# A change to a kernel

A Trainium2 kernel in raw Bass. Each change is traced through the code before it is run; then its result is given, and at the end why.

## The inputs

From the reference program:

~~~python
kernel_name = 'mk_adj_preln_d2_adj_r2_7ee320'
~~~

The reference program's inputs, by name, type and shape:

~~~text
x: float32 [8192, 128]
adj: float32 [8192, 8192]
L0_gnn_W: float32 [128, 128]
L0_gnn_b: float32 [128]
L1_gnn_gcn_w: float32 [128, 128]
L1_gnn_gcn_b: float32 [128]
L1_gnn_ln_g: float32 [128]
L1_gnn_ln_b: float32 [128]
L1_gnn_w_in: float32 [128, 512]
L1_gnn_conv_w: float32 [256, 4]
L1_gnn_conv_b: float32 [256]
L1_gnn_w_xp: float32 [256, 40]
L1_gnn_w_dt: float32 [8, 256]
L1_gnn_b_dt: float32 [256]
L1_gnn_A_log: float32 [256, 16]
L1_gnn_D_skip: float32 [256]
L1_gnn_w_out: float32 [256, 128]
~~~

## The kernel

This version passes the check below. Parts that the changes do not touch are left out, as marked.

~~~python
from contextlib import ExitStack
import concourse.bass as bass
from concourse import mybir
P = 128
N = 8192
F = 128
DI = 256
DS = 16
RANK = 8
HALVES = DI // P
# ... lines 11 to 25 stand in the diff
KP = 3 * NBC
KD = KP + RANK
CONV = 4
# ... lines 29 to 35 stand in the diff
def pass_a_order(i):
    lower, upper = list(range(BPS * i)), list(range(BPS * (i + 1), NB))
    total, products = len(lower) + len(upper), len(lower)
    return [(lower if (n + 1) * products // total > n * products // total else upper).pop(0) for n in range(total)]
# ... lines 40 to 45 stand in the diff
    loads += [("C", i, s) for i in range(NS) for s in range(BPS * (i + 1))]
    load_at = {key: q for q, key in enumerate(loads)}
    adds_at, blocks_at = {}, {}
    adds = blocks = 0
    for i in range(NS):
        for n, s in enumerate(pass_a_order(i)):
            adds += n > 0
            adds_at[load_at["A", i, s]] = adds + (n == 0)
            if s < BPS * i:
                blocks += 1
                blocks_at[load_at["A", i, s]] = blocks
# ... lines 57 to 76 stand in the diff
        if n == 5 and 0 <= k - 1 < NCH:
# ... lines 78 to 82 left out
    misc_at = {key: m for m, key in enumerate(misc)}
    with ExitStack() as ctx:
        def sb(name, shape, dt=F32):
            return ctx.enter_context(nc.sbuf_tensor(name, shape, dt))
        def sem(name):
            return ctx.enter_context(nc.semaphore(name))
        ring = sb("ring", [P, RING, BLOCK])
# ... lines 90 to 103 stand in the diff
        top[0] = after_xs
        s0 = work(STRIP)
        pre = work(STRIP)
        x1 = [work(STRIP) for _ in range(2)]
        l1_stage = work(STRIP)
        top[0] = 0
        def work2(*dims):
            size = 1
            for d in dims:
                size *= d
            v = work(size)
# ... lines 115 to 122 stand in the diff
        cv = work2(HALVES, T)
        u = [work2(HALVES, T) for _ in range(2)]
        sz = [work2(HALVES, T) for _ in range(2)]
        bcv = work2(T)
        dt = [work2(HALVES, T) for _ in range(2)]
        w = [work2(HALVES, T) for _ in range(2)]
# ... lines 129 to 135 stand in the diff
        ident = sb("ident", [P, P])
        pick = sb("pick", [KP, NBC], BF16)
        ones = sb("ones", [P, 1])
        w0t_sb = sb("w0t_sb", [P, F])
        b0_sb = sb("b0_sb", [P, F])
        gw_sb = sb("gw_sb", [P, F])
        gb_sb = sb("gb_sb", [P, F])
        ln_sb = sb("ln_sb", [P, 2])
        w_in_sb = sb("w_in_sb", [P, 2 * DI])
        conv_sb = sb("conv_sb", [P, HALVES, CONV])
        cols_sb = sb("cols_sb", [P, 3, HALVES])
# ... lines 147 to 151 left out
        dcol = sb("dcol", [P, N // P])
# ... lines 153 to 158 left out
        ps = ctx.enter_context(nc.psum_tensor("ps", [P, 8, MM], F32))
        acc0 = [ps[:, 0:2, :], ps[:, 2:4, :]]
        ps_deg = ps[:, 4, 0:TPS]
        acc1 = ps[:, 4:6, :]
        ps_w = ps[:, 6:8, :]
# ... lines 164 to 171 stand in the diff
        xs_in = [sem(f"xs_in{i}") for i in range(2)]
# ... lines 173 to 176 left out
        blocks_done = sem("blocks_done")
        diag_done = sem("diag_done")
# ... lines 179 to 182 left out
        normed = sem("normed")
        h0_ready = sem("h0_ready")
        part_ready = sem("part_ready")
        layer0_sum = sem("layer0_sum")
        s0_ready = sem("s0_ready")
        w_done = sem("w_done")
        x1_ready = sem("x1_ready")
# ... lines 190 to 196 stand in the diff
        act_step = sem("act_step")
        conv_done = sem("conv_done")
        u_ready = sem("u_ready")
        sz_ready = sem("sz_ready")
        parts_ready = sem("parts_ready")
        ex_ready = sem("ex_ready")
        w1_ready = sem("w1_ready")
# ... lines 204 to 211 stand in the diff
        state_saved = sem("state_saved")
        mult_done = sem("mult_done")
# ... lines 214 to 222 left out
        def tile_of(h, t):
            return h[:, t * F:(t + 1) * F]
        def rows(v, n):
# ... lines 226 to 231 stand in the diff
            (ident[:, :], ident_in), (w0t_sb[:, :], w0t), (b0_sb[:, :], b0.to_broadcast([P, F])),
            (gw_sb[:, :], gcn_w), (gb_sb[:, :], gcn_b.to_broadcast([P, F])),
            (ln_sb[:, 0:1], ln_g), (ln_sb[:, 1:2], ln_b), (w_in_sb[:, :], w_in),
# ... lines 235 to 240 left out
        def _(sp):
            def load(q):
                _, i, s = loads[q]
                old = q - RING
                if old >= 0:
                    if old in adds_at:
# ... lines 247 to 252 stand in the diff
                for s in pass_a_order(i):
                    load(load_at["A", i, s])
                for b in range(BPS):
                    if i:
                        sp.wait_ge(adds_done, adds_per_strip * i)
# ... lines 258 to 266 stand in the diff
            nc.gpsimd.memset(minus_half[:, :], -0.5).then_inc(consts_done, 1)
# ... lines 268 to 278 left out
            for g in range(FIRST_SLOT, LAST_SLOT):
# ... lines 280 to 282 left out
                if 0 <= k < NCH:
                    buf = hs[g % HSB]
# ... lines 285 to 292 stand in the diff
                        even = hs[(g - 1) % HSB]
                        nc.gpsimd.tensor_tensor(even, even, buf, ALU.add).then_inc(pair_done, 1)
        @block.vector
        def _(dve):
            steps = [0]
            def step(ins):
                steps[0] += 1
                ins.then_inc(dve_step, 1)
                dve.wait_ge(dve_step, steps[0])
            powers = [0]
            def norm_stats(tiles):
                n = len(tiles)
                for t, v in enumerate(tiles):
                    ins = nc.vector.bn_stats(stats[:, t, :], v)
                step(ins)
                for t in range(n):
                    ins = nc.vector.bn_aggr(mv[:, t, :], stats[:, t, :])
                step(ins)
                powers[0] += 1
                nc.vector.tensor_scalar(base[:, 0:n], mv[:, 0:n, 1], LN_EPS, None, ALU.add).then_inc(base_ready, 1)
            def norm_bias(n):
                dve.wait_ge(pow_done, powers[0])
                nc.vector.scalar_tensor_tensor(nmr[:, 0:n], mv[:, 0:n, 0], -1.0, rstd[:, 0:n],
                                               ALU.mult, ALU.mult).then_inc(norm_ready, 1)
# ... lines 317 to 325 left out
            for i in range(NS):
                order = [("ring", load_at["A", i, s]) for s in pass_a_order(i)] + [("diag", b) for b in range(BPS)]
                def arrived(where):
                    kind, q = where
                    if kind == "ring":
                        dve.wait_ge(ring_in[q % RING], 16 * (q // RING + 1))
                        return ring[:, q % RING, :]
                    dve.wait_ge(diag_in[q], 16 * (i + 1))
                    return diag[:, q, :]
# ... lines 335 to 355 left out
                nc.vector.tensor_copy(deg, rstd[:, :]).then_inc(norm_ready, 1)
                dve.wait_ge(norm_ready, powers[0])
# ... lines 358 to 386 stand in the diff
                if 0 <= k < NCH:
                    if n == 0:
                        dve.wait_ge(dt_ready, 2 * (k + 1))
                    dve.wait_ge(b_ready, g + 1)
# ... lines 391 to 396 left out
                    if k:
                        dve.wait_ge(state_saved, g - DS + 1)
                    if g // 2 >= HSB // 2:
                        dve.wait_ge(nsum_done, g // 2 - HSB // 2 + 1)
# ... lines 401 to 415 stand in the diff
                        dve.wait_ge(misc_full, misc_at["out", qk - 1] + 1)
                    for h in range(HALVES):
                        ins = nc.vector.scalar_tensor_tensor(yg[:, h, :], u[qk % 2][:, h, :], cols_sb[:, 2, h:h + 1],
                                                             y_ps[:, h, :], ALU.mult, ALU.add)
                    ins.then_inc(y_free, 1)
                    dve.wait_ge(y_free, qk + 1)
                    nc.vector.tensor_tensor(yg, yg, sz[qk % 2], ALU.mult).then_inc(yg_ready, 1)
                if n == 4 and pk < NCH:
# ... lines 424 to 430 stand in the diff
                    dve.wait_ge(normed, NORM_C + pk)
                    norm_stats([gbuf[:, t, :] for t in range(CT)])
                if n == 5 and pk < NCH:
                    norm_bias(CT)
# ... lines 435 to 441 stand in the diff
                    xc = xcp[pk % 2][:, h, :]
                    if pk:
# ... lines 444 to 451 left out
                    for tap in range(1, CONV):
                        ins = nc.vector.scalar_tensor_tensor(acc, xc[:, 1 + tap:1 + tap + T],
# ... lines 454 to 457 left out
                if n == 12 and pk < NCH:
# ... lines 459 to 464 stand in the diff
                    step(ins)
                    third = slice(2 * NBC, 3 * NBC)
                    step(nc.vector.tensor_tensor(bcv[third, :], bcv[third, :], pb[third, :], ALU.subtract))
                    nc.vector.tensor_copy(pb[third, :], bcv[third, :]).then_inc(parts_ready, 1)
# ... lines 469 to 482 left out
        def _(pe):
            def arrived(q):
                pe.wait_ge(ring_in[q % RING], 16 * (q // RING + 1))
                return ring[:, q % RING, :]
            def product(acc, h, s, blk, start, stop, todo=None):
                for a in range(JT):
                    for c in range(STRIP // MM):
                        last = nc.tensor.matmul(acc[:, c, :], tile_of(h, JT * s + a),
                                                blk[:, a * STRIP + c * MM:a * STRIP + (c + 1) * MM],
# ... lines 492 to 507 stand in the diff
                for t in range(TPS):
                    for a in range(JT):
                        last = nc.tensor.matmul(ps_deg[:, t:t + 1],
# ... lines 511 to 526 stand in the diff
                    src = s0
                for t in range(TPS):
                    last = nc.tensor.matmul(ps_w[:, t // CT, t % CT * F:(t % CT + 1) * F],
                                            src[:, t * P:(t + 1) * P], w0t_sb[:, :], start=True, stop=True)
# ... lines 531 to 566 stand in the diff
                    q = load_at["C", i, s]
                    blk = arrived(q) if (a, c) == (0, 0) else ring[:, q % RING, :]
                    if (s, a, c) == (0, 0, 0):
                        pe.wait_ge(normed, NORM_C)
# ... lines 571 to 575 left out
                    if (a, c) == (JT - 1, STRIP // MM - 1):
# ... lines 577 to 584 stand in the diff
                pk, qk = k + 1, k - 1
                if 0 <= g + 1 < NCH * DS:
# ... lines 587 to 589 left out
                        pe.wait_ge(dbu_done, g)
# ... lines 591 to 600 stand in the diff
                    first = G % (DS // 2) == 0
                    if first and G:
                        pe.wait_ge(y_free, G // (DS // 2))
# ... lines 604 to 608 left out
                    last.then_inc(nsum_done, 1)
# ... lines 610 to 624 stand in the diff
                                                    wo_sb[:, h, :], start=h == 0, stop=h == HALVES - 1)
                    last.then_inc(misc_full, 1)
# ... lines 627 to 645 stand in the diff
                        last.then_inc(misc_full, 1)
# ... lines 647 to 653 stand in the diff
        @block.scalar
        def _(act):
            for dst, src in weight_loads:
                act.dma_start(dst, src).then_inc(weights_in, 16)
            def load_xs(n, i):
                act.dma_start(xs[n % 2], x[:, i * STRIP:(i + 1) * STRIP]).then_inc(xs_in[n % 2], 16)
            def normalise(src, dst, n, func):
                for t in range(n):
                    last = nc.scalar.activation(dst[t], src[t], func, bias=nmr[:, t:t + 1], scale=rstd[:, t:t + 1])
                last.then_inc(normed, 1)
            load_xs(0, 0)
            load_xs(1, 1)
            act.wait_ge(weights_in, 16 * n_weights)
# ... lines 667 to 673 stand in the diff
                          [tile_of(h0, i * TPS + t) for t in range(TPS)], TPS, ACT.Relu)
                act.wait_ge(normed, i + 1)
                m = i + 2
                load_xs(m, m if m < NS else 2 * NS - 1 - m)
# ... lines 678 to 691 stand in the diff
                normalise([tile_of(x1[n % 2], t) for t in range(TPS)],
                          [tile_of(h1, i * TPS + t) for t in range(TPS)], TPS, ACT.Relu)
# ... lines 694 to 701 stand in the diff
                act.wait_ge(x1_out[b], 16 * NS // 2)
            act.wait_ge(l1_out, 16 * (NS - 1))
            act.wait_ge(w_done, NS)
            act.wait_ge(normed, NORM_C)
            for g in range(FIRST_SLOT, LAST_SLOT):
                k, n = divmod(g, DS)
# ... lines 708 to 717 stand in the diff
                        act.wait_ge(scan_done, 2 * g)
                    for h in range(HALVES):
# ... lines 720 to 738 stand in the diff
                        act.wait_ge(norm_ready, 3 * NS + pk + 1)
# ... lines 740 to 764 stand in the diff
                        act.wait_ge(act_step, pk + 1)
                        nc.scalar.activation(ex, ex, ACT.Exp, scale=-1.0).then_inc(ex_ready, 1)
                    if n == 13:
                        act.wait_ge(w1_ready, pk + 1)
                        nc.scalar.activation(w1, w1, ACT.Ln).then_inc(log_ready, 1)
                if n == 6 and 0 <= qk < NCH:
                    act.wait_ge(misc_free, misc_at["out", qk] + 1)
                    act.dma_start(rows(out[:, qk * T:(qk + 1) * T], CT), x1t[qk % 2]).then_inc(out_done[qk % 2], 16)
            for b in range(2):
                act.wait_ge(out_done[b], 16 * NCH // 2)
# ... lines 775 to 814 left out
~~~

## The check

Each version is built for the chip and then run in the instruction-level simulator with its race detector on. The run must end, and the outputs must be finite and agree with the reference within bounds. A version can fail by a data race, a semaphore race, a deadlock, NaN or inf, wrong values, a read of memory that it has not written, or a refusal by the build. The simulator fills memory that was never written with NaN and refuses most reads of bytes that still belong to an earlier tile.

## Change 1, to the kernel above

~~~diff
--- before.py
+++ after.py
@@ -11,15 +11,16 @@
 STRIP = 1024
 NS = N // STRIP
 TPS = STRIP // P
-BJ = 512
+BJ = 256
 JT = BJ // P
 NB = N // BJ
 BPS = STRIP // BJ
 BLOCK = JT * STRIP
 MM = 512
-RING = 4
+RING = 7
 T = 512
 NCH = N // T
+ARENA = 26 * STRIP
 CPS = STRIP // T
 CT = T // P
 NBC = 2 * DS
@@ -29,7 +30,9 @@
 LN_EPS = 1e-5
 DEG_EPS = 1e-9
 HSB = 4
+AHEAD = 4
 F32 = mybir.dt.float32
+F32R = mybir.dt.float32r
 BF16 = mybir.dt.bfloat16
 ALU = mybir.AluOpType
 ACT = mybir.ActivationFunctionType
@@ -40,6 +43,8 @@
 def build(nc, adj, x, w0t, b0, gcn_w, gcn_b, ln_g, ln_b, w_in, conv_w, conv_b, w_x, w_dt, b_dt, a_log, d_skip,
           w_out, ident_in, out):
     x1_dram = nc.dram_tensor("x1_scratch", (P, N // P * F), F32, kind="Internal").ap()
+    lower0_dram = nc.dram_tensor("lower0_scratch", (P, N), F32, kind="Internal").ap()
+    c_dram = nc.dram_tensor("c_scratch", (NCH, DS * T), F32, kind="Internal").ap()
     upper1_dram = nc.dram_tensor("upper1_scratch", (P, N), F32, kind="Internal").ap()
     loads = [("A", i, s) for i in range(NS) for s in pass_a_order(i)]
     loads += [("B", i, s) for i in reversed(range(NS)) for s in reversed(range(BPS * (i + 1), NB))]
@@ -57,20 +62,32 @@
         adds += BPS
     adds_per_strip = NB - 1
     assert adds == NS * adds_per_strip
+    pieces_at = {}
+    pieces = 0
     for q, (phase, _, _) in enumerate(loads):
-        if phase != "A":
+        if phase == "B":
+            pieces += JT
+            pieces_at[q] = pieces
+        if phase == "C":
             blocks += 1
             blocks_at[q] = blocks
     FIRST_SLOT, LAST_SLOT = -DS, NCH * DS + 8
-    products = {g: [] for g in range(FIRST_SLOT - 1, LAST_SLOT)}
-    for i in range(NS):
-        mms = [(i, s, a, h) for s in range(BPS * (i + 1)) for a in range(JT) for h in range(STRIP // MM)]
-        if i == 0:
-            products[FIRST_SLOT - 1] += mms
-            continue
-        start, end = DS * (CPS * i - 3) + 4, DS * (CPS * i - 1) + 2
-        for n, mm in enumerate(mms):
-            products[start + n * (end - start) // len(mms)].append(mm)
+    slots = list(range(FIRST_SLOT - 1, LAST_SLOT))
+    products = {g: [] for g in slots}
+    mms = [[(i, s, a, c) for s in range(BPS * (i + 1)) for a in range(JT) for c in range(STRIP // MM)]
+           for i in range(NS)]
+    products[FIRST_SLOT - 1] = mms[0]
+    handover = {0: FIRST_SLOT + 2}
+    start, end = FIRST_SLOT + 2, DS * (CPS * (NS - 1) - 1) + 2
+    total, n = sum(len(m) for m in mms[1:]), 0
+    for i in range(1, NS):
+        for mm in mms[i]:
+            products[start + n * (end - start) // total].append(mm)
+            n += 1
+        handover[i] = min(start + n * (end - start) // total + 1, end)
+        assert handover[i] <= DS * (CPS * i - 1) + 2
+        assert i < 2 or handover[i] > DS * (CPS * (i - 1) - 2) + 4
+    block_end = {load_at["C", i, s]: g for g in slots for i, s, _, _ in products[g]}
     misc = []
     for g in range(FIRST_SLOT, LAST_SLOT):
         k, n = divmod(g, DS)
@@ -90,14 +107,18 @@
         diag_h1 = sb("diag_h1", [P, BPS * BLOCK])
         diag = diag_h1[:, :].rearrange("p (b c) -> p b c", b=BPS)
         h1 = diag_h1[:, 0:N]
-        arena = sb("arena", [P, 3 * N])
+        arena_offset = nc.sbuf_base
+        arena = sb("arena", [P, ARENA])
         h0 = arena[:, 0:N]
-        part = arena[:, N:2 * N]
-        top = [2 * N]
+        adj_parts = nc.alloc_sbuf_tensor_at("adj_parts", [P, 2, 2, STRIP], F32R, offset=arena_offset + 4 * N)
+        h_parts = nc.alloc_sbuf_tensor_at("h_parts", [P, 2, 2, 2, JT * F], F32R,
+                                          offset=arena_offset + 4 * (N + 4 * STRIP))
+        top = [N + 4 * STRIP + 8 * JT * F]
         def work(cols):
             top[0] += cols
-            assert top[0] <= 3 * N
+            assert top[0] <= ARENA
             return arena[:, top[0] - cols:top[0]]
+        l0_sums = [work(STRIP) for _ in range(2)]
         xs = [work(STRIP) for _ in range(2)]
         after_xs = top[0]
         rowacc = work(BLOCK)
@@ -115,8 +136,7 @@
             if len(dims) == 2:
                 v = v.rearrange("p (a b) -> p a b", a=dims[0])
             return v
-        s1 = work2(STRIP)
-        l1_part = s1
+        s1 = [work2(STRIP) for _ in range(2)]
         gbuf = work2(CT, F)
         h_t = work2(T)
         xcp = [work2(HALVES, T + CONV) for _ in range(2)]
@@ -129,7 +149,7 @@
         da = [work2(HALVES, T) for _ in range(2)]
         dbu = work2(HALVES, T)
         hs = [work2(HALVES, T) for _ in range(HSB)]
-        csb = [work2(T) for _ in range(2)]
+        csb = [work2(2, T) for _ in range(2)]
         yg = work2(HALVES, T)
         x1t = [work2(CT, F) for _ in range(2)]
         parts = [sb(f"parts{i}", [KP, T], BF16) for i in range(2)]
@@ -164,8 +184,7 @@
         acc_c = ps[:, 2:4, :]
         y_ps = ps[:, 0:2, :]
         b_ps = [ps[:, 4, :], ps[:, 5, :]]
-        c_ps = ps[:, 6, :]
-        m_ps = ps[:, 7, :]
+        misc_ps = [ps[:, 6, :], ps[:, 7, :]]
         weights_in = sem("weights_in")
         ring_in = [sem(f"ring_in{i}") for i in range(RING)]
         diag_in = [sem(f"diag_in{i}") for i in range(BPS)]
@@ -190,7 +209,14 @@
         x1_out = [sem(f"x1_out{i}") for i in range(2)]
         l1_staged = sem("l1_staged")
         l1_out = sem("l1_out")
-        l1_back = sem("l1_back")
+        l1_back = [sem(f"l1_back{i}") for i in range(2)]
+        l0_out = [sem(f"l0_out{i}") for i in range(2)]
+        l0_back = [sem(f"l0_back{i}") for i in range(2)]
+        hi_ready = sem("hi_ready")
+        lo_ready = sem("lo_ready")
+        h_hi_ready = sem("h_hi_ready")
+        h_lo_ready = sem("h_lo_ready")
+        pieces_done = sem("pieces_done")
         s1_ready = sem("s1_ready")
         misc_full = sem("misc_full")
         misc_free = sem("misc_free")
@@ -204,8 +230,8 @@
         log_ready = sem("log_ready")
         dt_ready = sem("dt_ready")
         b_ready = sem("b_ready")
-        c_ready = sem("c_ready")
-        c_copied = sem("c_copied")
+        c_out = sem("c_out")
+        c_in = [sem(f"c_in{i}") for i in range(2)]
         da_ready = sem("da_ready")
         dbu_done = sem("dbu_done")
         scan_done = sem("scan_done")
@@ -226,6 +252,8 @@
             return v.rearrange("p (t f) -> p t f", t=n)
         def halves(v):
             return v.rearrange("p (h c) -> p h c", c=MM)
+        def misc_of(kind, k):
+            return misc_ps[misc_at[kind, k] % 2]
         def evacuated(eng, kind, k):
             eng.wait_ge(misc_free, misc_at[kind, k] + 1)
         weight_loads = [
@@ -247,6 +275,8 @@
                         sp.wait_ge(adds_done, adds_at[old])
                     if old in blocks_at:
                         sp.wait_ge(blocks_done, blocks_at[old])
+                    if old in pieces_at:
+                        sp.wait_ge(lo_ready, pieces_at[old])
                     sp.wait_ge(ring_in[q % RING], 16 * (q // RING))
                 sp.dma_start(ring[:, q % RING, :], adj[s, i]).then_inc(ring_in[q % RING], 16)
             for i in range(NS):
@@ -258,9 +288,24 @@
                         sp.wait_ge(diag_done, i)
                         sp.wait_ge(diag_in[b], 16 * i)
                     sp.dma_start(diag[:, b, :], adj[BPS * i + b, i]).then_inc(diag_in[b], 16)
-            for q, (phase, _, _) in enumerate(loads):
-                if phase != "A":
+            first_c = load_at["C", 0, 0]
+            for q in range(load_at["B", NS - 2, NB - 1], first_c):
+                load(q)
+            q = first_c
+            for g in slots:
+                pair = (g + 2) // 2
+                if g % 2 == 0 and 0 <= pair < NCH * DS // 2:
+                    k, n = divmod(2 * pair, DS)
+                    sp.wait_ge(c_out, 16 * (k + 1))
+                    if pair >= 2:
+                        sp.wait_ge(mult_done, 2 * pair - 2)
+                        sp.wait_ge(c_in[pair % 2], 16 * (pair // 2))
+                    sp.dma_start(csb[pair % 2], c_dram[k:k + 1, n * T:(n + 2) * T].rearrange("a (n t) -> a n t", n=2)
+                                 .to_broadcast([P, 2, T])).then_inc(c_in[pair % 2], 16)
+                while q < len(loads) and block_end.get(q - RING, g) <= g:
                     load(q)
+                    q += 1
+            assert q == len(loads)
         @block.gpsimd
         def _(pool):
             nc.gpsimd.memset(ones[:, :], 1.0).then_inc(consts_done, 1)
@@ -285,8 +330,8 @@
                     pool.wait_ge(scan_done, 2 * (g + 1))
                     nc.gpsimd.tensor_copy(state[:, :, n:n + 1], buf[:, :, T - 1:T]).then_inc(state_saved, 1)
                     pool.wait_ge(state_saved, g + 1)
-                    pool.wait_ge(c_copied, g + 1)
-                    nc.gpsimd.tensor_tensor(buf, buf, csb[g % 2].unsqueeze(1).to_broadcast([P, HALVES, T]),
+                    pool.wait_ge(c_in[g // 2 % 2], 16 * (g // 4 + 1))
+                    nc.gpsimd.tensor_tensor(buf, buf, csb[g // 2 % 2][:, g % 2:g % 2 + 1, :].to_broadcast([P, HALVES, T]),
                                             ALU.mult).then_inc(mult_done, 1)
                     if n % 2:
                         pool.wait_ge(mult_done, g + 1)
@@ -358,29 +403,60 @@
                 hv = rows(h0[:, i * STRIP:(i + 1) * STRIP], TPS)
                 nc.vector.tensor_tensor(hv, hv, deg.unsqueeze(2).to_broadcast([P, TPS, F]),
                                         ALU.mult).then_inc(h0_ready, 1)
-            for n, i in enumerate(reversed(range(NS))):
-                mine = part[:, i * STRIP:(i + 1) * STRIP]
-                if n == 0:
-                    dve.wait_ge(part_ready, NS)
-                else:
+            def low_part(r, q, a):
+                buf, blk = r % 2, r // JT
+                if a == 0:
+                    s = loads[q][2]
+                    dve.wait_ge(h_hi_ready, 2 * (blk + 1))
+                    for layer, h in enumerate((h0, h1)):
+                        nc.vector.tensor_tensor(h_parts[:, blk % 2, layer, 1, :],
+                                                h[:, JT * s * F:JT * (s + 1) * F],
+                                                h_parts[:, blk % 2, layer, 0, :].bitcast(F32), ALU.subtract)\
+                            .then_inc(h_lo_ready, 1)
+                dve.wait_ge(hi_ready, r + 1)
+                nc.vector.tensor_tensor(adj_parts[:, buf, 1, :], ring[:, q % RING, a * STRIP:(a + 1) * STRIP],
+                                        adj_parts[:, buf, 0, :].bitcast(F32), ALU.subtract).then_inc(lo_ready, 1)
+            def complete(n, stage):
+                i = NS - 1 - n
+                if stage == 0 and n:
                     dve.wait_ge(layer0_sum, n)
+                    dve.wait_ge(l0_back[n % 2], 16 * (n // 2 + 1))
                     dve.wait_ge(w_done, n)
-                    nc.vector.tensor_tensor(halves(s0), acc0[i % 2], halves(mine), ALU.add).then_inc(s0_ready, 1)
-                dve.wait_ge(w_done, n + 1)
-                deg = dcol[:, i * TPS:(i + 1) * TPS].unsqueeze(2).to_broadcast([P, TPS, F])
-                pv = rows(pre, TPS)
-                step(nc.vector.tensor_tensor(pv, ps_w.rearrange("p b (t f) -> p (b t) f", f=F), deg, ALU.mult))
-                step(nc.vector.tensor_tensor(pv, pv, b0_sb[:, :].unsqueeze(1).to_broadcast([P, TPS, F]), ALU.add))
-                dve.wait_ge(xs_in[n % 2], 16 * (NS // 2 + n // 2 + 1))
-                if n >= 2:
-                    dve.wait_ge(x1_out[n % 2], 16 * (n // 2))
-                if n:
-                    dve.wait_ge(normed, NS + n)
-                nc.vector.scalar_tensor_tensor(x1[n % 2], pre, 0.0, xs[n % 2], ALU.max, ALU.add)\
-                    .then_inc(x1_ready, 1)
-                dve.wait_ge(x1_ready, n + 1)
-                norm_stats([tile_of(x1[n % 2], t) for t in range(TPS)])
-                norm_bias(TPS)
+                    nc.vector.tensor_tensor(halves(s0), acc0[i % 2], halves(l0_sums[n % 2]), ALU.add)\
+                        .then_inc(s0_ready, 1)
+                if stage == 1:
+                    dve.wait_ge(w_done, n + 1)
+                    deg = dcol[:, i * TPS:(i + 1) * TPS].unsqueeze(2).to_broadcast([P, TPS, F])
+                    pv = rows(pre, TPS)
+                    step(nc.vector.tensor_tensor(pv, ps_w.rearrange("p b (t f) -> p (b t) f", f=F), deg, ALU.mult))
+                    step(nc.vector.tensor_tensor(pv, pv, b0_sb[:, :].unsqueeze(1).to_broadcast([P, TPS, F]),
+                                                 ALU.add))
+                    dve.wait_ge(xs_in[n % 2], 16 * (NS // 2 + n // 2 + 1))
+                    if n >= 2:
+                        dve.wait_ge(x1_out[n % 2], 16 * (n // 2))
+                    if n:
+                        dve.wait_ge(normed, NS + n)
+                    nc.vector.scalar_tensor_tensor(x1[n % 2], pre, 0.0, xs[n % 2], ALU.max, ALU.add)\
+                        .then_inc(x1_ready, 1)
+                    dve.wait_ge(x1_ready, n + 1)
+                if stage == 3:
+                    norm_stats([tile_of(x1[n % 2], t) for t in range(TPS)])
+                if stage == 4:
+                    norm_bias(TPS)
+            for stage in range(5):
+                complete(0, stage)
+            r = 0
+            for n, i in enumerate(reversed(range(NS - 1))):
+                strip_pieces = [(load_at["B", i, s], a) for s in reversed(range(BPS * (i + 1), NB)) for a in range(JT)]
+                for m, (q, a) in enumerate(strip_pieces):
+                    if r >= 2:
+                        dve.wait_ge(pieces_done, r - 1)
+                    low_part(r, q, a)
+                    r += 1
+                    if n:
+                        complete(n, m)
+            for stage in range(5):
+                complete(NS - 1, stage)
             for g in range(FIRST_SLOT, LAST_SLOT):
                 k, n = divmod(g, DS)
                 pk, qk = k + 1, k - 1
@@ -401,15 +477,17 @@
                     for h in range(HALVES):
                         nc.vector.tensor_tensor_scan(hs[g % HSB][:, h, :], da[g % 2][:, h, :], dbu[:, h, :],
                                                      state[:, h, n:n + 1], ALU.mult, ALU.add).then_inc(scan_done, 1)
-                if n == 2 and pk < NCH and pk % CPS == 0:
-                    i = pk // CPS
+                for i in range(NS):
+                    if handover[i] != g:
+                        continue
                     dve.wait_ge(blocks_done, blocks_at[load_at["C", i, BPS * (i + 1) - 1]])
                     if i < NS - 1:
-                        dve.wait_ge(l1_back, 16 * (i + 1))
-                        nc.vector.tensor_tensor(halves(s1), acc_c, halves(l1_part), ALU.add).then_inc(s1_ready, 1)
+                        dve.wait_ge(l1_back[i % 2], 16 * (i // 2 + 1))
+                        nc.vector.tensor_tensor(halves(s1[i % 2]), acc_c, halves(s1[i % 2]), ALU.add)\
+                            .then_inc(s1_ready, 1)
                     else:
-                        dve.wait_ge(misc_full, misc_at["gcn", pk - 1] + 1)
-                        nc.vector.tensor_copy(halves(s1), acc_c).then_inc(s1_ready, 1)
+                        dve.wait_ge(misc_full, misc_at["gcn", CPS * (i - 1) - 1] + 1)
+                        nc.vector.tensor_copy(halves(s1[i % 2]), acc_c).then_inc(s1_ready, 1)
                 if n == 3 and 0 <= qk < NCH:
                     dve.wait_ge(nsum_done, DS // 2 * (qk + 1))
                     if qk:
@@ -424,7 +502,7 @@
                     dve.wait_ge(misc_full, misc_at["gcn", pk] + 1)
                     if pk:
                         dve.wait_ge(misc_full, misc_at["tr", pk - 1] + 1)
-                    nc.vector.tensor_tensor(gbuf, rows(m_ps, CT), gb_sb[:, :].unsqueeze(1).to_broadcast([P, CT, F]),
+                    nc.vector.tensor_tensor(gbuf, rows(misc_of("gcn", pk), CT), gb_sb[:, :].unsqueeze(1).to_broadcast([P, CT, F]),
                                             ALU.add).then_inc(misc_free, 1)
                     dve.wait_ge(misc_free, misc_at["gcn", pk] + 1)
                     step(nc.vector.tensor_scalar(gbuf, gbuf, 0.0, None, ALU.max))
@@ -435,7 +513,7 @@
                 if n == 5 and 0 <= qk < NCH:
                     dve.wait_ge(misc_full, misc_at["out", qk] + 1)
                     dve.wait_ge(x1t_in[qk % 2], 16 * (qk // 2 + 1))
-                    nc.vector.tensor_tensor(x1t[qk % 2], rows(m_ps, CT), x1t[qk % 2], ALU.add)\
+                    nc.vector.tensor_tensor(x1t[qk % 2], rows(misc_of("out", qk), CT), x1t[qk % 2], ALU.add)\
                         .then_inc(misc_free, 1)
                 if n in (8, 9) and pk < NCH:
                     h = n - 8
@@ -459,6 +537,7 @@
                     pb = parts[pk % 2]
                     evacuated(dve, "dbc", pk)
                     step(nc.vector.tensor_copy(pb[:, :], bcv[0:KP, :]))
+                    dve.wait_ge(c_out, 16 * (pk + 1))
                     step(nc.vector.tensor_tensor(bcv[0:KP, :], bcv[0:KP, :], pb[:, :], ALU.subtract))
                     for r in (1, 2):
                         ins = nc.vector.tensor_copy(pb[r * NBC:(r + 1) * NBC, :], bcv[r * NBC:(r + 1) * NBC, :])
@@ -492,16 +571,22 @@
                                                 start=start and a == 0, stop=stop and a == JT - 1)
                 return last
             pe.wait_ge(consts_done, 3)
+            def diagonal(i):
+                pe.wait_ge(h0_ready, i + 1)
+                for b in range(BPS):
+                    pe.wait_ge(diag_in[b], 16 * (i + 1))
+                    last = product(acc0[i % 2], h0, BPS * i + b, diag[:, b, :], i == 0 and b == 0, b == BPS - 1)
+                last.then_inc(diag_done, 1)
             for i in range(NS):
+                lower = [s for s in pass_a_order(i) if s < BPS * i]
                 if i >= 2:
                     pe.wait_ge(part_ready, i - 1)
-                first = True
-                for s in pass_a_order(i):
-                    if s < BPS * i:
-                        pe.wait_ge(h0_ready, s // BPS + 1)
-                        product(acc0[i % 2], h0, s, arrived(load_at["A", i, s]), first, False)\
-                            .then_inc(blocks_done, 1)
-                        first = False
+                for n, s in enumerate(lower):
+                    if n == min(AHEAD, len(lower) - BPS):
+                        diagonal(i - 1)
+                    pe.wait_ge(h0_ready, s // BPS + 1)
+                    product(acc0[i % 2], h0, s, arrived(load_at["A", i, s]), n == 0, False)\
+                        .then_inc(blocks_done, 1)
                 pe.wait_ge(adds_done, adds_per_strip * (i + 1))
                 if i:
                     pe.wait_ge(h0_ready, i)
@@ -511,16 +596,11 @@
                                                 rowacc[:, a * STRIP + t * P:a * STRIP + (t + 1) * P], ones[:, :],
                                                 start=a == 0, stop=a == JT - 1)
                 last.then_inc(fold_done, 1)
-                pe.wait_ge(h0_ready, i + 1)
-                for b in range(BPS):
-                    pe.wait_ge(diag_in[b], 16 * (i + 1))
-                    last = product(acc0[i % 2], h0, BPS * i + b, diag[:, b, :], first, b == BPS - 1)
-                    first = False
-                last.then_inc(diag_done, 1)
+            diagonal(NS - 1)
             def through_w(n, i):
                 if n == 0:
-                    pe.wait_ge(part_ready, NS)
-                    src = part[:, i * STRIP:(i + 1) * STRIP]
+                    pe.wait_ge(l0_back[0], 16)
+                    src = l0_sums[0]
                 else:
                     pe.wait_ge(s0_ready, n)
                     pe.wait_ge(x1_ready, n)
@@ -531,36 +611,37 @@
                 last.then_inc(w_done, 1)
             pe.wait_ge(weights_in, 16 * n_weights)
             through_w(0, NS - 1)
+            def split_product(acc, r, a, layer, start, stop):
+                buf, blk = r % 2, r // JT
+                for adj_part, h_part in ((0, 0), (0, 1), (1, 0)):
+                    if adj_part:
+                        pe.wait_ge(lo_ready, r + 1)
+                    for c in range(STRIP // MM):
+                        last = nc.tensor.matmul(
+                            acc[:, c, :], h_parts[:, blk % 2, layer, h_part, a * F:(a + 1) * F],
+                            adj_parts[:, buf, adj_part, c * MM:(c + 1) * MM],
+                            start=start and (adj_part, h_part) == (0, 0), stop=stop and adj_part == 1)
+                return last
+            r = 0
             for n, i in enumerate(reversed(range(NS - 1))):
-                blocks = list(reversed(range(BPS * (i + 1), NB)))
-                jobs = []
-                for m, s in enumerate(blocks):
-                    jobs.append((0, s))
+                strip_pieces = [(s, a) for s in reversed(range(BPS * (i + 1), NB)) for a in range(JT)]
+                if n < 2:
+                    pe.wait_ge(part_ready, NS)
+                else:
+                    pe.wait_ge(s0_ready, n - 1)
+                for m, (s, a) in enumerate(strip_pieces):
+                    start, stop = m == 0, m == len(strip_pieces) - 1
+                    pe.wait_ge(hi_ready, r + 1)
+                    pe.wait_ge(h_lo_ready, 2 * (r // JT + 1))
+                    last = split_product(acc0[i % 2], r, a, 0, start, stop)
+                    if stop:
+                        last.then_inc(layer0_sum, 1)
+                    if start and n:
+                        pe.wait_ge(l1_staged, n)
+                    split_product(acc1, r, a, 1, start, stop).then_inc(pieces_done, 1)
+                    r += 1
                     if m == 0 and n:
-                        jobs.append(("w", None))
-                    if m < len(blocks) - BPS:
-                        jobs.append((1, s))
-                jobs += [(1, s) for s in blocks[-BPS:]]
-                for layer, s in jobs:
-                    if layer == "w":
                         through_w(n, i + 1)
-                        continue
-                    q = load_at["B", i, s]
-                    blk = arrived(q)
-                    if layer == 0:
-                        if s == blocks[0]:
-                            if n < 2:
-                                pe.wait_ge(part_ready, NS)
-                            else:
-                                pe.wait_ge(s0_ready, n - 1)
-                        last = product(acc0[i % 2], h0, s, blk, s == blocks[0], s == blocks[-1])
-                        if s == blocks[-1]:
-                            last.then_inc(layer0_sum, 1)
-                    else:
-                        pe.wait_ge(normed, NS + NS - s // BPS)
-                        if s == blocks[0] and n:
-                            pe.wait_ge(l1_staged, n)
-                        product(acc1, h1, s, blk, s == blocks[0], s == blocks[-1]).then_inc(blocks_done, 1)
             through_w(NS - 1, 0)
             def c_products(mms):
                 for i, s, a, c in mms:
@@ -577,8 +658,9 @@
                         last.then_inc(blocks_done, 1)
             def use_misc(key):
                 m = misc_at[key]
-                if m:
-                    pe.wait_ge(misc_free, m)
+                if m >= 2:
+                    pe.wait_ge(misc_free, m - 1)
+                return misc_ps[m % 2]
             c_products(products[FIRST_SLOT - 1])
             for g in range(FIRST_SLOT, LAST_SLOT):
                 k, n = divmod(g, DS)
@@ -591,10 +673,6 @@
                     pv = parts[kk % 2]
                     nc.tensor.matmul(b_ps[(g + 1) % 2], pick[:, nn:nn + 1].to_broadcast([KP, P]), pv[:, :],
                                      start=True, stop=True).then_inc(b_ready, 1)
-                    if g + 1:
-                        pe.wait_ge(c_copied, g + 1)
-                    nc.tensor.matmul(c_ps, pick[:, DS + nn:DS + nn + 1].to_broadcast([KP, P]), pv[:, :],
-                                     start=True, stop=True).then_inc(c_ready, 1)
                 G, odd = divmod(g - 4, 2)
                 if not odd and 0 <= G < NCH * DS // 2:
                     pe.wait_ge(pair_done, G + 1)
@@ -610,15 +688,15 @@
                 if pk < NCH:
                     if n == 3:
                         pe.wait_ge(s1_ready, pk // CPS + 1)
-                        use_misc(("gcn", pk))
+                        m_ps = use_misc(("gcn", pk))
                         for t in range(CT):
                             c = pk % CPS * T + t * P
-                            last = nc.tensor.matmul(m_ps[:, t * F:(t + 1) * F], s1[:, c:c + P], gw_sb[:, :],
+                            last = nc.tensor.matmul(m_ps[:, t * F:(t + 1) * F], s1[pk // CPS % 2][:, c:c + P], gw_sb[:, :],
                                                     start=True, stop=True)
                         last.then_inc(misc_full, 1)
                 if n == 5 and 0 <= qk < NCH:
                     pe.wait_ge(yg_ready, qk + 1)
-                    use_misc(("out", qk))
+                    m_ps = use_misc(("out", qk))
                     for t in range(CT):
                         for h in range(HALVES):
                             last = nc.tensor.matmul(m_ps[:, t * F:(t + 1) * F], yg[:, h, t * P:(t + 1) * P],
@@ -627,19 +705,19 @@
                 if pk < NCH:
                     if n == 6:
                         pe.wait_ge(normed, NORM_C + pk + 1)
-                        use_misc(("tr", pk))
+                        m_ps = use_misc(("tr", pk))
                         for t in range(CT):
                             last = nc.tensor.transpose(m_ps[:, t * P:(t + 1) * P], gbuf[:, t, :], ident[:, :])
                         last.then_inc(misc_full, 1)
                     if 7 <= n <= 10:
                         c = n - 7
                         evacuated(pe, "tr", pk)
-                        use_misc((f"xz{c}", pk))
+                        m_ps = use_misc((f"xz{c}", pk))
                         nc.tensor.matmul(m_ps, w_in_sb[:, c * P:(c + 1) * P], h_t, start=True, stop=True)\
                             .then_inc(misc_full, 1)
                     if n == 11:
                         pe.wait_ge(u_ready, pk + 1)
-                        use_misc(("dbc", pk))
+                        m_ps = use_misc(("dbc", pk))
                         for h in range(HALVES):
                             last = nc.tensor.matmul(m_ps[0:KD, :], wx_sb[:, h, :], u[pk % 2][:, h, :],
                                                     start=h == 0, stop=h == HALVES - 1)
@@ -647,7 +725,7 @@
                     if n == 12:
                         for h in range(HALVES):
                             evacuated(pe, "dbc", pk)
-                            use_misc((f"dt{h}", pk))
+                            m_ps = use_misc((f"dt{h}", pk))
                             nc.tensor.matmul(m_ps, wdt_sb[KP:KD, h * P:(h + 1) * P], bcv[KP:KD, :],
                                              start=True, stop=True).then_inc(misc_full, 1)
                 c_products(products[g])
@@ -667,7 +745,11 @@
             nc.scalar.activation(a_sb[:, :, :], a_sb[:, :, :], ACT.Exp).then_inc(a_done, 1)
             def move_part(i):
                 act.wait_ge(diag_done, i + 1)
-                nc.scalar.activation(halves(part[:, i * STRIP:(i + 1) * STRIP]), acc0[i % 2], ACT.Copy).then_inc(part_ready, 1)
+                if i >= 2:
+                    act.wait_ge(l0_out[i % 2], 16 * (i // 2))
+                nc.scalar.activation(halves(l0_sums[i % 2]), acc0[i % 2], ACT.Copy).then_inc(part_ready, 1)
+                act.wait_ge(part_ready, i + 1)
+                act.dma_start(lower0_dram[:, i * STRIP:(i + 1) * STRIP], l0_sums[i % 2]).then_inc(l0_out[i % 2], 16)
             for i in range(NS):
                 act.wait_ge(norm_ready, 2 * i + 1)
                 normalise([tile_of(xs[i % 2], t) for t in range(TPS)],
@@ -678,14 +760,29 @@
                 if i:
                     move_part(i - 1)
             move_part(NS - 1)
-            for n, i in enumerate(reversed(range(NS))):
-                if n:
-                    act.wait_ge(blocks_done, blocks_at[load_at["B", i, BPS * (i + 1)]])
-                    if n > 1:
-                        act.wait_ge(l1_out, 16 * (n - 1))
-                    nc.scalar.activation(halves(l1_stage), acc1, ACT.Copy).then_inc(l1_staged, 1)
-                    act.wait_ge(l1_staged, n)
-                    act.dma_start(upper1_dram[:, i * STRIP:(i + 1) * STRIP], l1_stage).then_inc(l1_out, 16)
+            def load_l0(n):
+                i = NS - 1 - n
+                act.dma_start(l0_sums[n % 2], lower0_dram[:, i * STRIP:(i + 1) * STRIP]).then_inc(l0_back[n % 2], 16)
+            for b in range(2):
+                act.wait_ge(l0_out[b], 16 * NS // 2)
+            for n in range(2):
+                load_l0(n)
+            def high_part(r, q, a):
+                buf, blk = r % 2, r // JT
+                if r >= 2:
+                    act.wait_ge(pieces_done, r - 1)
+                if a == 0:
+                    s = loads[q][2]
+                    for layer, h in enumerate((h0, h1)):
+                        if layer:
+                            act.wait_ge(normed, NS + NS - s // BPS)
+                        nc.scalar.activation(h_parts[:, blk % 2, layer, 0, :], h[:, JT * s * F:JT * (s + 1) * F],
+                                             ACT.Copy).then_inc(h_hi_ready, 1)
+                    act.wait_ge(ring_in[q % RING], 16 * (q // RING + 1))
+                nc.scalar.activation(adj_parts[:, buf, 0, :], ring[:, q % RING, a * STRIP:(a + 1) * STRIP],
+                                     ACT.Copy).then_inc(hi_ready, 1)
+            def layer1_input(n):
+                i = NS - 1 - n
                 act.wait_ge(norm_ready, 2 * NS + n + 1)
                 if n == 0:
                     act.wait_ge(diag_done, NS)
@@ -694,8 +791,32 @@
                 act.dma_start(x1_dram[:, i * STRIP:(i + 1) * STRIP], x1[n % 2]).then_inc(x1_out[n % 2], 16)
                 m = n + 2
                 if m < NS:
-                    act.wait_ge(x1_ready, n + 1)
                     load_xs(m, NS - 1 - m)
+                    if n:
+                        act.wait_ge(s0_ready, n)
+                    else:
+                        act.wait_ge(w_done, 1)
+                    load_l0(m)
+            def move_layer1(n, i):
+                act.wait_ge(pieces_done, pieces_at[load_at["B", i, BPS * (i + 1)]])
+                if n:
+                    act.wait_ge(l1_out, 16 * n)
+                nc.scalar.activation(halves(l1_stage), acc1, ACT.Copy).then_inc(l1_staged, 1)
+                act.wait_ge(l1_staged, n + 1)
+                act.dma_start(upper1_dram[:, i * STRIP:(i + 1) * STRIP], l1_stage).then_inc(l1_out, 16)
+            layer1_input(0)
+            r = 0
+            for n, i in enumerate(reversed(range(NS - 1))):
+                strip_pieces = [(load_at["B", i, s], a) for s in reversed(range(BPS * (i + 1), NB)) for a in range(JT)]
+                for m, (q, a) in enumerate(strip_pieces):
+                    high_part(r, q, a)
+                    r += 1
+                    if n and m == 0:
+                        move_layer1(n - 1, i + 1)
+                    if n and m == 5:
+                        layer1_input(n)
+            move_layer1(NS - 2, 0)
+            layer1_input(NS - 1)
             def load_x1t(k):
                 act.dma_start(x1t[k % 2], rows(x1_dram[:, k * T:(k + 1) * T], CT)).then_inc(x1t_in[k % 2], 16)
             for b in range(2):
@@ -708,10 +829,6 @@
                 pk, qk = k + 1, k - 1
                 if 0 <= g + 1 < NCH * DS:
                     kk, nn = divmod(g + 1, DS)
-                    act.wait_ge(c_ready, g + 2)
-                    if g + 1 >= 2:
-                        act.wait_ge(mult_done, g)
-                    nc.scalar.activation(csb[(g + 1) % 2], c_ps, ACT.Copy).then_inc(c_copied, 1)
                     if nn == 0:
                         act.wait_ge(dt_ready, 2 * kk + 1)
                     if g + 1 >= 2:
@@ -720,19 +837,21 @@
                         last = nc.scalar.activation(da[(g + 1) % 2][:, h, :], dt[kk % 2][:, h, :], ACT.Exp,
                                                     scale=a_sb[:, h, nn:nn + 1])
                     last.then_inc(da_ready, 1)
-                if n == 0 and pk < NCH and pk % CPS == 0 and pk // CPS < NS - 1:
-                    i = pk // CPS
-                    if pk:
-                        act.wait_ge(misc_full, misc_at["gcn", pk - 1] + 1)
-                    act.dma_start(l1_part, upper1_dram[:, i * STRIP:(i + 1) * STRIP]).then_inc(l1_back, 16)
+                for i in range(NS - 1):
+                    if max(handover[i] - 2, FIRST_SLOT) == g:
+                        if i >= 2:
+                            act.wait_ge(misc_full, misc_at["gcn", CPS * (i - 1) - 1] + 1)
+                        act.dma_start(s1[i % 2], upper1_dram[:, i * STRIP:(i + 1) * STRIP])\
+                            .then_inc(l1_back[i % 2], 16)
                 if n == 1 and 0 <= k < NCH:
                     if k >= 2:
                         act.wait_ge(out_done[k % 2], 16 * (k // 2))
                     load_x1t(k)
                 ex, w1 = w[pk % 2], dt[pk % 2]
                 if pk < NCH:
-                    def evacuate(key, dst, src, **more):
+                    def evacuate(key, dst, **more):
                         act.wait_ge(misc_full, misc_at[key] + 1)
+                        src = misc_of(*key)[0:dst.shape[0], :]
                         nc.scalar.activation(dst, src, ACT.Identity if more else ACT.Copy, **more)\
                             .then_inc(misc_free, 1)
                     if n == 5:
@@ -740,25 +859,28 @@
                         g4 = [gbuf[:, t, :] for t in range(CT)]
                         normalise(g4, g4, CT, ACT.Identity)
                     if n == 6:
-                        evacuate(("tr", pk), h_t, m_ps, scale=ln_sb[:, 0:1], bias=ln_sb[:, 1:2])
+                        evacuate(("tr", pk), h_t, scale=ln_sb[:, 0:1], bias=ln_sb[:, 1:2])
                     if n in (7, 8):
                         if pk >= 2:
                             act.wait_ge(conv_done, HALVES * pk)
-                        evacuate((f"xz{n - 7}", pk), xcp[pk % 2][:, n - 7, CONV:CONV + T], m_ps)
+                        evacuate((f"xz{n - 7}", pk), xcp[pk % 2][:, n - 7, CONV:CONV + T])
                     if n in (9, 10):
                         if pk >= 2:
                             act.wait_ge(yg_ready, pk - 1)
-                        evacuate((f"xz{n - 7}", pk), sz[pk % 2][:, n - 9, :], m_ps)
+                        evacuate((f"xz{n - 7}", pk), sz[pk % 2][:, n - 9, :])
                     if n == 10:
                         act.wait_ge(conv_done, HALVES * (pk + 1))
                         nc.scalar.activation(u[pk % 2], cv, ACT.Silu).then_inc(u_ready, 1)
                         evacuated(act, "xz3", pk)
                         nc.scalar.activation(sz[pk % 2], sz[pk % 2], ACT.Silu).then_inc(sz_ready, 1)
                     if n == 11:
-                        evacuate(("dbc", pk), bcv[0:KD, :], m_ps[0:KD, :])
+                        evacuate(("dbc", pk), bcv[0:KD, :])
+                        evacuated(act, "dbc", pk)
+                        act.dma_start(c_dram[pk:pk + 1, :].rearrange("a (n t) -> (a n) t", n=DS), bcv[DS:2 * DS, :])\
+                            .then_inc(c_out, 16)
                     if n == 12:
                         for h in range(HALVES):
-                            evacuate((f"dt{h}", pk), cv[:, h, :], m_ps, bias=cols_sb[:, 1, h:h + 1],
+                            evacuate((f"dt{h}", pk), cv[:, h, :], bias=cols_sb[:, 1, h:h + 1],
                                      scale=1.0)
                         evacuated(act, "dt1", pk)
                         nc.scalar.activation(ex, cv, ACT.Abs).then_inc(act_step, 1)
~~~

### Trace

1. Hunks in order.
 - Constants: BJ 256 gives JT=2, NB=32, BPS=4, BLOCK=2048. RING=7, ARENA=26·1024, AHEAD, F32R.
 - DRAM: `lower0_dram` and `c_dram` added.
 - Schedule: `pieces_at`, one even spread of pass-C matmuls over slots, `handover`, `block_end`.
 - Arena: `part` goes. `adj_parts`, `h_parts` and `l0_sums` come in; `s1` is doubled; `csb` holds pairs.
 - PSUM: `c_ps`/`m_ps` become `misc_ps` in banks 6 and 7.
 - Semaphores: `l1_back`, `l0_out`, `l0_back` and `c_in` pairs; `hi_ready`, `lo_ready`, `h_*`, `pieces_done`, `c_out`.
 - SP: pass-B and pass-C loads, plus `csb` loads per slot.
 - Pool: reads `csb` by pairs.
 - DVE: `low_part`, `complete(n, stage)`, handover by slot.
 - PE: delayed `diagonal`, `split_product`, two misc banks.
 - ACT: `move_part` to DRAM, `high_part`, `move_layer1`, `s1` loads, C rows written to DRAM.

2. Space. Ring 7·8192 = 57344 B, diag 32768 B, arena 106496 B, total 196608 B. Before: 65536 + 32768 + 98304 = 196608 B. The sum is unchanged. Phase-3 `work2` columns: 2048+512+512+2064+1024+2048+2048+512+2048+2048+2048+1024+4096+2048+1024+1024 = 26128, under 26624. Pass-B columns: 8192+4096+2048+2048+2048+5·1024 = 23552. The asserts for these hold.

3. Does the delayed diagonal in pass A hang? For i=1, `lower` has 4 blocks, so min(4, 0)=0 and `diagonal(0)` comes first; it waits `h0_ready` 1, which strip 0's fold feeds. SP's diag load for strip i waits `diag_done` i, met by `diagonal(i-1)` inside strip i. For i=7 it runs at n=4. Reuse of `acc0[i % 2]` is held by `pe.wait_ge(part_ready, i - 1)`. No cycle.

4. Pass B buffers. Piece r writes `adj_parts[r%2]` after `pieces_done` ≥ r-1, which covers piece r-2. ACT writes the high part, DVE waits `hi_ready` r+1 and writes the low part, and PE waits `hi_ready` and `lo_ready`. SP refills a ring slot after `lo_ready` ≥ `pieces_at[old]`, and that DVE read follows ACT's through `hi_ready`. `h_parts[blk%2]` is rewritten at r=2·blk after 2·blk-1 pieces, past block blk-2. Ordered.

5. Pass B cycles. Strip n has 8(n+1) pieces. For n=1, DVE stages 0 to 4 follow pieces m=0..4, `through_w(1, 6)` follows PE piece 0, and ACT runs `layer1_input(1)` after m=5. The first `h1` tile of strip 6 is needed at m=8, whose wait is `normed` ≥ 8+8-6 = 10, reached at m=5. For n=6 the newest strip starts at m=48. The cycle does not form.

6. The arena switch: `s1[0]` lies over `h0`. ACT's first `s1` load follows `act.wait_ge(w_done, NS)` and `normed` NORM_C; PE's last `through_w` follows all pieces, hence all DVE and ACT reads of `h0`. `csb` overlaps `x1[1]` and `l1_stage`, and its load waits `c_out`, after ACT has waited for `x1_out` and `l1_out`. Closed.

7. The new C path. The row write to `c_dram` follows `evacuated(act, "dbc", pk)`. SP waits `c_out` 16(k+1). `csb[pair%2]` is refilled after `mult_done` 2·pair-2. DVE changes `bcv` only after `c_out`. Ordered by those waits.

8. Pass-C spread. Strip i has 4(i+1)·2·2 = 16(i+1) matmuls. Total for 1..7 is 560; start=-14, end=210, span 224, so slot = -14 + floor(0.4n). Cumulative ends: 32, 80, 144, 224, 320, 432, 560. Handovers: -1, 19, 44, 76, 115, 159, 210. The upper bounds 18, 50, 82, 114, 146, 178, 210 hold, and the lower ones too.

9. Does the next strip start before the handover slot? Strip i+1's first matmul has index n equal to that cumulative end, so it sits in slot -14+floor(0.4n) = handover[i]-1. For i=3, n=144: floor(57.6)=57, slot 43, and handover[3]=44. Matmul 143 is also in slot 43. So `c_products(products[43])` ends strip 3 and begins strip 4 in the one `acc_c` (banks 2, 3). Previously the next strip began two slots after the previous handover.

10. What holds PE there? The lines after `if (s, a, c) == (0, 0, 0)` are partly left out. Strip 4's start overwrites sums that DVE has not yet moved, so either PE waits for `s1_ready` 4 there, or nothing orders the overwrite with DVE's read. The known program needs that ordering for its single accumulator, so the wait is the likely content.

11. With that wait, can DVE reach the handover in slot 44? Its branch stands after the scan. Before the scan DVE executes `dve.wait_ge(nsum_done, g // 2 - HSB // 2 + 1)`, here 22-2+1 = 21. PE gives increment 21 at G=20, from `divmod(g - 4, 2)`, which is g=44. That is PE's slot 44, behind `c_products(products[43])` on its in-order stream. PE in slot 43 waits for DVE's slot-44 handover, and DVE in slot 44 waits for PE's slot-44 sum. Neither advances.

12. Why earlier handovers survive. Handover 1 is slot -1, before any scan. Handover 2 is slot 19: the wait is 9-1 = 8, given by G=7 at PE slot 18, and PE stalls only at the end of slot 18, after giving it. `b_ready` 20 comes from the matmul issued at the start of PE slot 18. So odd handovers pass, and 44 is the first even one with scans running. Slot 76 has the same pattern.

13. Remaining places. `misc_ps` waits `misc_free` m-1 before reusing a bank two keys later, and readers use the same parity. `s1[i%2]` is reloaded after the last `gcn` of strip i-2, at key CPS(i-1)-1. Ring loads for pass C run 7 blocks ahead, about 11 slots, so SP adds no cycle.

14. Weighing. The circular wait at slots 43/44 does not depend on timing. It rests on the unprinted `s1_ready` wait in `c_products`; without it the same place would be an unordered overwrite of banks 2 and 3. The forecast is a deadlock in pass C at the handover of strip 3.

Verdict before the run: it deadlocks (chance of passing: 7 in 100).

### Result

The version failed with a semaphore race.

~~~text
SemaphoreRace: Activation (I-18259) waits for semaphore $148 misc_free >= 20, which can be met by DVE (I-6501) (incremented it to 20) and also by Activation (I-18257) (incremented it to 21): on hardware the wait may pass after either.
~~~

## Trying a fix

Keys per full chunk likely run gcn, out, tr, xz0 to xz3, dbc, dt0, dt1; the first two chunks lack out, so gcn 2 is 18, out 0 is 19, tr 2 is 20. Activation's store of `out` waits for 20, DVE's evacuation of out. The change's `pe.wait_ge(misc_free, m - 1)` lets tr be filled at 19, so Activation's evacuation, counted as 21, is unordered with DVE's. The repair tried here orders tr's increment after out's. Waiting before tr suffices: gcn already follows dt1 through `dt_ready`, and both banks stay. Step 11's cycle is a separate fault, likely hidden behind this one: PE's slot 43 needs DVE's handover in slot 44. Dropping `+ 1` puts each handover in the slot where the next strip begins.

~~~diff
--- before.py
+++ after.py
@@ -85,5 +85,5 @@
             products[start + n * (end - start) // total].append(mm)
             n += 1
-        handover[i] = min(start + n * (end - start) // total + 1, end)
+        handover[i] = min(start + n * (end - start) // total, end)
         assert handover[i] <= DS * (CPS * i - 1) + 2
         assert i < 2 or handover[i] > DS * (CPS * (i - 1) - 2) + 4
@@ -860,4 +860,5 @@
                         normalise(g4, g4, CT, ACT.Identity)
                     if n == 6:
+                        act.wait_ge(misc_free, misc_at["tr", pk])
                         evacuate(("tr", pk), h_t, scale=ln_sb[:, 0:1], bias=ln_sb[:, 1:2])
                     if n in (7, 8):
~~~

Activation now raises `misc_free` for tr only after out is counted, and DVE's slot-5 evacuation needs nothing from Activation's slot 6. Handovers become -2, 18, 43, 75, 114, 158, 210; both asserts hold. At an even handover, DVE's scan needs a sum that PE gives before that slot's `c_products`, so the cycle opens. The risk is a later count or an unprinted wait that the early stop hid. Chance of passing: 77 in 100.

The patched version passed the check.

The pass confirms the `misc_free` repair as a cure: the store's wait now comes after the out add. It gives up an overlap: Activation's tr evacuation waits for that add. The key order and the `s1_ready` wait were guesses at left-out lines, and the handover line was not tried alone, so the cycle is unproven. "each handover" is too wide: strip 7's stays 210, with no next strip. The patched version was not run on a chip.

## Why change 1 failed

Where all increments are of 1, as on `misc_free`, a wait for a count names one event only if each increment that it does not count comes after it or after the increments that it counts. Before the change, PE filled a key only once every earlier key had been released, so two engines could share one counter. A chip could be harmed: its engines are unsynchronized, as the Trainium skill's architecture page says, so the output DMA could read `x1t` before the residual add.

The trace in hindsight. Step 13 went wrong: "`misc_ps` waits `misc_free` m-1 before reusing a bank two keys later". It took a count of m-1 to mean that keys 0 to m-2 were free. DVE and ACT both increment `misc_free`, so that holds only if they finish in key order. Comparing `if m >= 2: pe.wait_ge(misc_free, m - 1)` with the exact-key wait at ACT's n == 6, right after its "tr" evacuation, would have shown it.

Steps 8, 9 and 11 recount correctly, with handovers -1, 19, 44, 76, 115, 159, 210. Their circular wait rests on an unprinted `s1_ready` wait, and no run shows it: the failing run ended in the race, whose place at slot 22 comes earlier, and the patched version also moves the handovers of strips 1 to 6 one slot earlier. A likely second fault was ranked first, while the earlier slot was closed in one line.

To carry over. When one shared buffer becomes two and the reuse wait is loosened from m to m-1, check every exact-key wait on the shared counter: if two engines increment it, list whether the next key's release can now come before this one's.
